# A change to a kernel

A Trainium2 kernel in raw Bass. Each change is traced through the code before it is run; then its result is given, and at the end why.

## The inputs

The reference program's inputs, by name, type and shape:

~~~text
L0_attn_x: float32 [4, 512, 128]
L0_attn_Wq: float32 [128, 128]
L0_attn_bq: float32 [128]
L0_attn_Wk: float32 [128, 128]
L0_attn_bk: float32 [128]
L0_attn_Wv: float32 [128, 128]
L0_attn_bv: float32 [128]
L0_ffn_W_enc: float32 [128, 256]
L0_ffn_b_enc: float32 [256]
L0_ffn_W_s2c: float32 [256, 64]
L0_ffn_b_s2c: float32 [64]
L0_ffn_Wr: float32 [64, 8]
L0_ffn_br: float32 [8]
L0_ffn_W1: float32 [8, 64, 128]
L0_ffn_b1: float32 [8, 128]
L0_ffn_W2: float32 [8, 128, 64]
L0_ffn_b2: float32 [8, 64]
L0_ffn_W_c2s: float32 [64, 256]
L0_ffn_b_c2s: float32 [256]
L0_ffn_W_dec: float32 [256, 128]
L0_ffn_b_dec: float32 [128]
L0_ffn_ln_g: float32 [128]
L0_ffn_ln_b: float32 [128]
~~~

## The kernel

This version passes the check below. Parts that the changes do not touch are left out, as marked.

~~~python
from contextlib import ExitStack
import concourse.bass as bass
from concourse import mybir
ALU = mybir.AluOpType
ACT = mybir.ActivationFunctionType
AX_X = mybir.AxisListType.X
F32 = mybir.dt.float32
BF16 = mybir.dt.bfloat16
U32 = mybir.dt.uint32
P = 128
EPS = 1e-5
WARM_UP = 6
# ... lines 13 to 18 left out
):
    B, S, D = x.shape
    H = W_enc.shape[1]
    M = W_s2c.shape[1]
    E = Wr.shape[1]
    EH = W1.shape[2]
    T = S // P
    TH = T // 2
    SH = S // 2
    HC = H // P
    assert D == P and EH == P and M == 64 and E == 8 and T * D == 512 and HC == 2
    SCALE = float(D) ** -0.5
    R_ENC, R_C2S, R_B1 = 0, HC, 2 * HC
    R_S2C = R_B1 + E
# ... lines 33 to 38 stand in the diff
            return ctx.enter_context(nc.sbuf_tensor(name, shape, dt))
        def psum(name, shape):
            return ctx.enter_context(nc.psum_tensor(name, shape, F32))
        def sem(name):
            return ctx.enter_context(nc.semaphore(name))
# ... lines 44 to 95 left out
        z_squares = sb("z_squares", [P, TH, D])
        z_square_sum = sb("z_square_sum", [P, TH])
        g_all = sb("g_all", [P, D])
# ... lines 99 to 114 stand in the diff
        spikes = sb("spikes", [P, 2, HC, S])
        cont = sb("cont", [P, 2, SH])
# ... lines 117 to 137 left out
        zn = sb("zn", [P, 2, T, D])
        LN_X, LN_ATT, LN_MID, LN_DEC, LN_Z = range(5)
        HALVES = [(0, TH), (TH, T)]
# ... lines 141 to 148 left out
        def parts_done(n, b, i):
            return sum(len(parts(n, k)) for k in range(b)) + i + 1
        stats = sb("stats", [P, 5, 2, T, 6])
        mean_var = sb("mean_var", [P, 5, 2, T, 2])
        eps_term = sb("eps_term", [P, 2, T])
        var_eps = sb("var_eps", [P, 5, 2, T])
# ... lines 155 to 157 left out
        warm = sb("warm", [P, 1])
        zeros = sb("zeros", [P, 4 * P], BF16)
# ... lines 160 to 167 stand in the diff
            return [(ps_a, 0, S)] if b else [(ps_o[:, 0], 0, SH), (ps_o[:, 1], SH, S)]
        def cont_bank(b):
# ... lines 170 to 175 stand in the diff
            return ps_c if b == 0 else ps_o
        HIDDEN_BANKS = [(ps_s, ps_c, ps_s, ps_c), (ps_s, ps_c, ps_o, ps_s), (ps_o, ps_s, ps_c, ps_o)]
# ... lines 178 to 182 left out
        def spikes2_bank(b, h, c):
            return (ps_s if b == B - 1 and c else ps_c)[:, h, c * SH:(c + 1) * SH]
        def token_halves(ap):
            return ap.rearrange("p (h s) -> p h s", h=2)
        def decoded_bank(b, t):
# ... lines 188 to 194 stand in the diff
        def c2s_done(b, c):
            return b + 1 + (c if b == B - 1 else 0)
        def scaled_bank(h):
            return ps_o[:, 1] if h else ps_a
# ... lines 199 to 206 left out
        d_w1 = sem("d_w1")
        d_w2 = sem("d_w2")
# ... lines 209 to 214 stand in the diff
        d_out = sem("d_out")
        g_zero = sem("g_zero")
# ... lines 217 to 222 stand in the diff
        g_rstd = [sem(f"g_rstd{n}") for n in range(5)]
        g_mean = sem("g_mean")
        g_out = sem("g_out")
# ... lines 226 to 239 left out
        pe_o = sem("pe_o")
# ... lines 241 to 252 left out
        a_wa = sem("a_wa")
        a_y = sem("a_y")
# ... lines 255 to 260 stand in the diff
        a_cont = sem("a_cont")
        a_e2 = sem("a_e2")
        a_moe = sem("a_moe")
        a_c2s = sem("a_c2s")
        a_dec_square = sem("a_dec_square")
# ... lines 266 to 276 left out
        v_stats = [sem(f"v_stats{n}") for n in range(5)]
        v_mv = [sem(f"v_mv{n}") for n in range(5)]
# ... lines 279 to 284 stand in the diff
        v_logit = sem("v_logit")
        v_top = sem("v_top")
# ... lines 287 to 290 left out
        v_gated = sem("v_gated")
        v_z1 = sem("v_z1")
# ... lines 293 to 299 left out
        def _(sp):
# ... lines 301 to 321 left out
            for half in range(2):
                sp.dma_start(w1[half * M:(half + 1) * M], W1.rearrange("e m h -> m e h")).then_inc(d_w1, 16)
            sp.dma_start(x_in[:, 2], x_dram[2]).then_inc(d_x[2][0], 16)
            for half in range(2):
                sp.dma_start(w_c2s[half * M:(half + 1) * M], W_c2s).then_inc(d_c2s, 16)
            sp.dma_start(g_all[:, :], ln_g.partition_broadcast(P)).then_inc(d_ln, 16)
            sp.dma_start(b_all[:, :], ln_b.partition_broadcast(P)).then_inc(d_ln, 16)
            sp.dma_start(x_in[:, 3], x_dram[3]).then_inc(d_x[3][0], 16)
            def store(b, i):
                t0, t1 = parts(LN_Z, b)[i]
                if b == 1:
# ... lines 333 to 340 stand in the diff
                    sp.wait_ge(pe_moe, b - 1)
                else:
                    sp.wait_ge(g_zero_rows, 4)
                sp.dma_start(gateT[0:E, b % 2], gates_dram[b].ap()).then_inc(d_gateT[b % 2], 16)
                for j, (e0, e1) in enumerate(FETCHES):
                    sp.dma_start(gate_all[:, b % 2, e0:e1],
# ... lines 347 to 352 left out
            sp.wait_ge(d_out, 16 * parts_done(LN_Z, B - 1, 1))
        @block.gpsimd
        def _(pool):
# ... lines 356 to 361 left out
                                    pattern=[[-1, P]], channel_multiplier=1).then_inc(g_const, 1)
            nc.gpsimd.affine_select(out=centre[:, :], in_=centre[:, :], compare_op=ALU.not_equal, fill=1.0 - 1.0 / P,
# ... lines 364 to 369 stand in the diff
                pool.wait_ge(v_veps[n], parts_done(n, b, i))
                nc.gpsimd.tensor_tensor(rstd[part], var_eps[part], minus_half[:, t0:t1], ALU.pow).then_inc(g_rstd[n], 1)
            def minus_means(b):
                pool.wait_ge(g_rstd[LN_Z], b + 1)
                pool.wait_ge(v_mean, 1)
                nc.gpsimd.tensor_tensor(mean_rstd[:, b % 2], minus_mean[:, b % 2], rstd[:, LN_Z, b % 2],
# ... lines 376 to 382 stand in the diff
            nc.gpsimd.memset(ones_bf[:, :], 1.0).then_inc(g_ones, 1)
            for h in range(2):
                inverse_std(LN_X, 1, h)
            pool.wait_ge(d_s2c, 16)
            nc.gpsimd.tensor_scalar(w_s2c[:, :, :], w_s2c_raw[:, :, :], 0.5, None, ALU.mult).then_inc(g_s2c, 1)
# ... lines 388 to 399 left out
            for m in (1, 2):
                for h in range(2):
                    inverse_std(LN_ATT, m, h)
                    inverse_std(LN_MID, m, h)
            pool.wait_ge(v_wdec, 8)
            pool.wait_ge(v_bdec, 1)
            pool.wait_ge(d_ln, 32)
# ... lines 407 to 412 stand in the diff
            nc.gpsimd.tensor_tensor(b_z_rest[:, :], b_z[:, :], b_z_hi[:, :], ALU.subtract).then_inc(g_bz, 1)
# ... lines 414 to 419 left out
            nc.gpsimd.tensor_copy(b_z_stack[32:33], b_z_mid[32:33]).then_inc(g_bz, 1)
# ... lines 421 to 431 stand in the diff
            inverse_std(LN_Z, 1, 0)
            minus_means(1)
            z_add(1)
            inverse_std(LN_DEC, 2, 0)
            inverse_std(LN_Z, 2, 0)
            inverse_std(LN_DEC, B - 1, 0)
# ... lines 438 to 441 left out
        def _(act):
            def w_out():
                act.wait_ge(pe_wqk, 1)
                act.wait_ge(d_qk_bias, 32)
                for i in range(2):
                    nc.scalar.activation(w_qkT[:, i], ps_c[:, 0, i * D:(i + 1) * D], ACT.Identity,
                                         bias=b_qk[:, i:i + 1], scale=float(P)).then_inc(a_wqk, 1)
            def w_a_out():
                act.wait_ge(pe_wa, 1)
                nc.scalar.activation(w_a[:, :], ps_c[:, 1, 0:D], ACT.Identity, scale=SCALE / P ** 2).then_inc(a_wa, 1)
            def xnT_out(b, halves=(0, 1)):
                for i, (bank, s0, s1) in enumerate(xnT_halves(b)):
                    if i not in halves:
                        continue
                    act.wait_ge(pe_xnT, b + i + (b > 0) + 1)
                    if b == 0:
                        act.wait_ge(g_ones, 1)
                    nc.scalar.activation(xnT[:, b % 2, s0:s1], bank[:, s0:s1], ACT.Identity,
                                         bias=ones[:, 0:1]).then_inc(a_xnT, 1)
# ... lines 461 to 483 stand in the diff
                nc.scalar.activation(hT[:, b % 2], ps_a[:, :], ACT.Identity).then_inc(a_hT, 1)
            def spike(b, c):
                act.wait_ge(pe_enc, HC * b + c + 1)
                nc.scalar.activation(spikes[:, b % 2, c], enc_bank(b, c), ACT.Tanh,
                                     bias=bias_half[:, c:c + 1], scale=0.5).then_inc(a_enc, 1)
            def cont_out(b):
                act.wait_ge(pe_cont, b + 1)
                if b == 0:
                    act.wait_ge(v_bcont, 1)
                nc.scalar.activation(cont[:, b % 2], cont_bank(b)[:, 0:SH], ACT.Identity, bias=b_cont[:, :]).then_inc(a_cont, 1)
            def second_exp(b):
                act.wait_ge(v_diff, b + 1)
                nc.scalar.activation(e2[:, b % 2], top_diff[:, b % 2], ACT.Exp).then_inc(a_e2, 1)
            def gate_out(b):
                act.wait_ge(v_gate_blocks, b + 1)
                act.dma_start(gates_dram[b].ap().rearrange("e (t j r) -> j (e t) r", t=T, r=32),
                              gate_blocks[:, b % 2]).then_inc(d_gate_out[b], 16)
            def moe_out(b):
                act.wait_ge(pe_moe, b + 1)
                nc.scalar.activation(moeT[:, b % 2], ps_t[:, 0:SH], ACT.Identity).then_inc(a_moe, 1)
            def spike2(b, c):
                act.wait_ge(pe_c2s, c2s_done(b, c))
                nc.scalar.activation(spikes2[:, b % 2, c].rearrange("p (h s) -> p h s", h=2),
                                     ps_c[:, :, c * SH:(c + 1) * SH], ACT.Tanh,
                                     bias=bias_half[:, HC + c:HC + c + 1], scale=0.5).then_inc(a_c2s, 1)
# ... lines 509 to 513 left out
            def dec_square(b, i):
                if b >= 2:
                    act.wait_ge(pe_dec, parts_done(LN_DEC, b, i))
                else:
                    act.wait_ge(v_z1, parts_done(LN_DEC, b, i))
                for t in range(*parts(LN_DEC, b)[i]):
                    nc.scalar.activation(dec_squares[:, b % 2, t], decoded(b, t), ACT.Square,
                                         accum_out=dec_square_sum[:, b % 2, t:t + 1]).then_inc(a_dec_square, 1)
# ... lines 522 to 569 left out
            spike(0, 1)
            xnT_out(2)
            attn_squares(1, 1)
            y_out(2)
            cont_out(0)
            exps(2, 0)
# ... lines 576 to 617 stand in the diff
            for c in range(HC):
                spike2(1, c)
            spike(3, 0)
            spike(3, 1)
            gate_out(2)
            cont_out(3)
# ... lines 624 to 640 left out
        def _(pe):
# ... lines 642 to 673 left out
            def project_y(b):
                if b == 0:
                    pe.wait_ge(a_wa, 1)
                for i, (bank, s0, s1) in enumerate(y_halves(b)):
                    pe.wait_ge(a_xnT, b + i + (b > 0) + 1)
                    nc.tensor.matmul(bank[:, s0:s1], w_a[:, :], xnT[:, b % 2, s0:s1],
                                     start=True, stop=True).then_inc(pe_y, 1)
            def project_v(b):
                if b == 0:
                    pe.wait_ge(v_wv, 3)
                    pe.wait_ge(a_y, 2)
                else:
                    pe.wait_ge(a_y, b + 2)
                for t in range(T):
                    mm = nc.tensor.matmul((ps_a if b else ps_o[:, 1])[:, t * P:(t + 1) * P],
                                          xnT[:, b % 2, t * P:(t + 1) * P], wv[:, :], start=True, stop=True)
                mm.then_inc(pe_v, 1)
            def scores(b, t):
# ... lines 692 to 699 left out
                if b == B - 1 and t < 2:
                    pe.wait_ge(v_gated, 6)
                elif T * b + t >= 2:
                    pe.wait_ge(a_exp, T * b + t - 1)
                nc.tensor.matmul(ps_s[:, t % 2], yT[:, b % 2, t * P:(t + 1) * P], xnT[:, b % 2],
                                 start=True, stop=True).then_inc(pe_s, 1)
            def turn_probs(b, t):
                pe.wait_ge(a_exp, T * b + t + 1)
                if T * b + t >= 1:
# ... lines 709 to 716 stand in the diff
                mm.then_inc(pe_pT, 1)
            def attend(b, t):
                pe.wait_ge(a_pT, T * b + t + 1)
                if t == 0:
# ... lines 721 to 733 stand in the diff
                    pe.wait_ge(a_v, b + 2)
# ... lines 735 to 742 stand in the diff
            def encode(b, c):
                pe.wait_ge(a_hT, b + 1)
                if c == 0:
                    if b == 0:
# ... lines 747 to 754 stand in the diff
                                 start=True, stop=True).then_inc(pe_enc, 1)
            def to_cont(b):
                if b == 0:
                    pe.wait_ge(a_pT, 2 * T)
                elif b == 1:
                    pe.wait_ge(a_v, B)
                else:
                    pe.wait_ge(a_hT, B)
                for c in range(HC):
                    pe.wait_ge(a_enc, HC * b + c + 1)
                    for h in range(2):
                        mm = nc.tensor.matmul(cont_bank(b)[h * M:(h + 1) * M, 0:SH], w_s2c[:, c],
# ... lines 767 to 769 left out
            def route(b):
                pe.wait_ge(a_cont, b + 1)
                if b == 0:
                    pe.wait_ge(d_router, 48)
                for u in range(TH):
                    for h in range(2):
                        half = slice(h * M, (h + 1) * M)
                        mm = nc.tensor.matmul(logit_banks(b)[:, h, u * E:(u + 1) * E],
                                              cont[half, b % 2, u * P:(u + 1) * P], w_r[half, :], start=True, stop=True)
                mm.then_inc(pe_logit, 1)
            def hidden_pair(b, p):
# ... lines 781 to 787 stand in the diff
                    if p >= 2:
                        pe.wait_ge(v_gated, E * b + 2 * (p - 1))
                elif b == 2:
                    if p == 0:
                        pe.wait_ge(v_gated, E + 6)
                    elif p == 1:
                        pe.wait_ge(a_c2s, HC * b)
                        pe.wait_ge(v_z1, parts_done(LN_DEC, 1, 1))
                        pe.wait_ge(a_dec_square, T * b)
                    elif p == 2:
                        pe.wait_ge(v_logit, B)
                    else:
                        pe.wait_ge(v_gated, E * b + 2)
                elif p == 2:
                    pe.wait_ge(a_c2s, HC * b)
                else:
                    pe.wait_ge(v_gated, {0: E * 2 + 6, 1: E * 3, 3: E * 3 + 2}[p])
                for e in range(2 * p, 2 * p + 2):
                    for h in range(2):
                        half = slice(h * M, (h + 1) * M)
                        mm = nc.tensor.matmul(hidden_banks(b, e)[:, h], w1[half, e], cont[half, b % 2],
                                              start=True, stop=True)
                mm.then_inc(pe_h, 1)
            def expert_biases(b):
                pe.wait_ge(d_gateT[b % 2], 16 * (b // 2 + 1))
# ... lines 813 to 820 stand in the diff
                else:
                    pe.wait_ge(a_moe, b)
                for h in range(2):
                    nc.tensor.matmul(ps_t[h * M:(h + 1) * M, 0:SH], b2_plus[:, :], gateT[:, b % 2, h * SH:(h + 1) * SH],
                                     start=True, stop=False)
            def expert_out(b, e):
                pe.wait_ge(v_gated, E * b + e + 1)
                for h in range(2):
                    mm = nc.tensor.matmul(ps_t[h * M:(h + 1) * M, 0:SH], w2[:, e], gated[:, e, h * SH:(h + 1) * SH],
                                          start=False, stop=(e == E - 1))
                if e == E - 1:
                    mm.then_inc(pe_moe, 1)
            def to_spikes(b):
                pe.wait_ge(a_moe, b + 1)
                if b == 0:
                    pe.wait_ge(d_c2s, 32)
                for c in range(HC):
                    for h in range(2):
                        half = slice(h * M, (h + 1) * M)
                        mm = nc.tensor.matmul(spikes2_bank(b, h, c), w_c2s[half, c * P:(c + 1) * P],
                                              moeT[half, b % 2], start=True, stop=True)
                    if b == B - 1 or c == HC - 1:
                        mm.then_inc(pe_c2s, 1)
# ... lines 844 to 847 left out
            def decode_part(b, i):
                t0, t1 = parts(LN_DEC, b)[i]
                decode_bias(b, t0, t1)
                for c in range(HC):
                    pe.wait_ge(a_c2s, HC * b + HC * i + c + 1)
                    for t in range(t0, t1):
                        mm = nc.tensor.matmul(decoded(b, t), spikes2[:, b % 2, c, t * P:(t + 1) * P], w_dec[:, c],
                                              start=False, stop=(c == HC - 1 and t == t1 - 1))
                mm.then_inc(pe_dec, 1)
            def decode_scaled(h):
                b = B - 1
                t0, t1 = HALVES[h]
                if h == 0:
                    pe.wait_ge(g_bz, 7)
                    pe.wait_ge(v_z1, parts_done(LN_DEC, b - 1, 0))
                bank = scaled_bank(h)
                nc.tensor.matmul(bank[:, t0 * P:t1 * P].rearrange("p (t d) -> p t d", d=D), ones_bf[:, :],
                                 b_z_stack[:, :].unsqueeze(1).to_broadcast([P, t1 - t0, D]), start=True, stop=False)
                for t in range(t0, t1):
                    for c in range(HC):
                        mm = nc.tensor.matmul(bank[:, t * P:(t + 1) * P], spikes2[:, b % 2, c, t * P:(t + 1) * P],
                                              w_z[:, c], start=False, stop=(c == HC - 1 and t == t1 - 1))
                mm.then_inc(pe_scaled, 1)
            def decode(b, t):
                if b == 0 and t == 0:
# ... lines 873 to 880 stand in the diff
                        decode_bias(b, t0, t1)
                for c in range(HC):
                    mm = nc.tensor.matmul(decoded(b, t), spikes2[:, b % 2, c, t * P:(t + 1) * P], w_dec[:, c],
                                          start=False, stop=(last and c == HC - 1))
                if last:
                    mm.then_inc(pe_dec, 1)
# ... lines 887 to 931 left out
            for e in range(E):
                mm = nc.tensor.matmul(ps_c[0:E, 1, 0:M], b1_diag[:, e], w2[:, e], start=(e == 0), stop=(e == E - 1))
# ... lines 934 to 944 left out
            route(0)
            scores(2, 1)
            project_v(2)
            pe.wait_ge(v_wdec, 8)
            pe.wait_ge(v_logit, 1)
# ... lines 950 to 1004 stand in the diff
            expert_out(1, 6)
            expert_out(1, 7)
            route(2)
            hidden_pair(2, 0)
            to_spikes(1)
# ... lines 1010 to 1044 left out
        def _(dve):
# ... lines 1046 to 1056 left out
            def normed(n, b, i, source, result, done):
                t0, t1 = parts(n, b)[i]
                dve.wait_ge(g_rstd[n], parts_done(n, b, i))
                for t in range(t0, t1):
                    nc.vector.tensor_scalar(result(t), source(t), mean_var[:, n, b % 2, t, 0:1], inv(n, b, t),
                                            ALU.subtract, ALU.mult).then_inc(done, 1)
            def inv(n, b, t):
                return rstd[:, n, b % 2, t:t + 1]
# ... lines 1065 to 1067 left out
            def x_norm(b):
                for i in range(len(parts(LN_X, b))):
                    normed(LN_X, b, i, lambda t: x_in[:, b, t], lambda t: xn[:, b % 2, t], v_xn)
            def row_max(b, t):
                dve.wait_ge(pe_s, T * b + t + 1)
# ... lines 1073 to 1096 stand in the diff
                if b == 0:
                    dve.wait_ge(d_router, 48)
                nc.vector.tensor_tensor(logits[:, i].rearrange("p (r u) e -> p r u e", r=2),
                                        logit_banks(b)[:, :, 0:2 * E].rearrange("p r (u e) -> p r u e", u=2),
                                        br_all[:, :].unsqueeze(1).unsqueeze(1).to_broadcast([P, 2, 2, E]),
                                        ALU.add).then_inc(v_logit, 1)
                dve.wait_ge(v_logit, b + 1)
# ... lines 1104 to 1112 left out
            def router_weights(b):
# ... lines 1114 to 1143 left out
            def router_gates(b):
                router_weights(b)
                router_blocks(b)
            def gate_hidden(b, e):
                pair = (0, 2, 1, 3)[e // 2] if b == 2 else e // 2
                dve.wait_ge(pe_h, E // 2 * b + pair + 1)
                dve.wait_ge(d_gate_in[b % 2][FETCH_OF[e]], 16 * (b // 2 + 1))
                if e == 0 and b >= 1:
                    dve.wait_ge(pe_moe, b)
                nc.vector.scalar_tensor_tensor(token_halves(gated[:, e]), hidden_banks(b, e), b1_minus[:, e:e + 1],
                                               token_halves(gate_all[:, b % 2, e]),
                                               ALU.max, ALU.mult).then_inc(v_gated, 1)
            def dec_scale(b, i):
                t0, t1 = parts(LN_DEC, b)[i]
                if b >= 2:
                    dve.wait_ge(a_dec_square, T * b + t1)
                else:
                    dve.wait_ge(pe_dec, parts_done(LN_DEC, b, i))
                if b == 0:
                    dve.wait_ge(d_ln, 32)
                nc.vector.tensor_tensor(z1[:, b % 2, t0:t1],
                                        decoded_bank(b, t0)[:, t0 * P:t1 * P].rearrange("p (t d) -> p t d", d=D),
                                        g_all[:, :].unsqueeze(1).to_broadcast([P, t1 - t0, D]),
                                        ALU.mult).then_inc(v_z1, 1)
# ... lines 1168 to 1203 left out
            def z_last_var():
                dve.wait_ge(a_z_square, TH)
                nc.vector.tensor_scalar(var_eps[:, LN_Z, (B - 1) % 2, 0:TH], z_square_sum[:, :], 1.0 / D, EPS,
                                        ALU.mult, ALU.add).then_inc(v_veps[LN_Z], 1)
            def z_means(b, i):
                t0, t1 = parts(LN_Z, b)[i]
                nc.vector.tensor_scalar(minus_mean[:, b % 2, t0:t1], mean_var[:, LN_Z, b % 2, t0:t1, 0], -1.0, None,
                                        ALU.mult).then_inc(v_mean, 1)
            def z_centre(b):
                for t in range(T):
                    nc.vector.tensor_scalar(zn[:, b % 2, t], z[:, b % 2, t], mean_var[:, LN_Z, b % 2, t, 0:1], None,
                                            ALU.subtract).then_inc(v_zn, 1)
            def z_add(b, i):
                dve.wait_ge(g_rstd[LN_Z], parts_done(LN_Z, b, i))
# ... lines 1218 to 1224 stand in the diff
            x_stats(0, 1)
            x_norm(0)
# ... lines 1227 to 1231 left out
            nc.vector.tensor_scalar(wv[:, :], ps_s[:, 1, 0:D], wv_mean[:, 0:1], None, ALU.subtract).then_inc(v_wv, 1)
# ... lines 1233 to 1304 left out
            mid_stats(2, 1)
            gate_hidden(0, 4)
            gate_hidden(0, 5)
            mid_norm(2, 1)
            gate_hidden(0, 6)
# ... lines 1310 to 1315 stand in the diff
            nc.vector.tensor_tensor(b_dec_rest[:, :], b_dec_sum[:, :], b_dec_hi[:, :], ALU.subtract).then_inc(v_bdec, 1)
            dve.wait_ge(v_bdec, 3)
            nc.vector.tensor_copy(b_dec_mid[:, :], b_dec_rest[:, :]).then_inc(v_bdec, 1)
            dve.wait_ge(v_bdec, 4)
            nc.vector.tensor_copy(b_dec_stack[0:1], b_dec_hi[0:1]).then_inc(v_bdec, 1)
# ... lines 1321 to 1341 stand in the diff
            mid_norm(3, 1)
            gate_hidden(1, 6)
            gate_hidden(1, 7)
# ... lines 1345 to 1405 left out
~~~

## The check

Each version is built for the chip and then run in the instruction-level simulator with its race detector on. The run must end, and the outputs must be finite and agree with the reference within bounds. A version can fail by a data race, a semaphore race, a deadlock, NaN or inf, wrong values, a read of memory that it has not written, or a refusal by the build. The simulator fills memory that was never written with NaN and refuses most reads of bytes that still belong to an earlier tile.

## Change 1, to the kernel above

~~~diff
--- before.py
+++ after.py
@@ -33,6 +33,7 @@
     ROWS = R_S2C + 1
     x_dram = x.rearrange("b (p t) d -> b p t d", t=T)
     out_dram = out.rearrange("b (p t) d -> b p t d", t=T)
+    v_dram = nc.dram_tensor("v_last", [P, T * (D + 1)], F32)
     gates_dram = [nc.dram_tensor(f"gates{b}", [E, S], F32) for b in range(B)]
     with ExitStack() as ctx:
         def sb(name, shape, dt=F32):
@@ -99,16 +100,19 @@
         b_all = sb("b_all", [P, D])
         x_in = sb("x_in", [P, B, T, D])
         x_mid = sb("x_mid", [P, B, T, D])
-        x_out = sb("x_out", [P, B, T, D])
         xn = sb("xn", [P, 2, T, D])
         xnT = sb("xnT", [P, 2, S])
         yT = sb("yT", [P, 2, S])
-        v = sb("v", [P, 2, T, D])
+        v = sb("v", [P, 2, T, D + 1])
         neg_max = sb("neg_max", [P, 2, T])
         prob_sum = sb("prob_sum", [P, 2, T])
         probs = sb("probs", [P, 2, T, S])
         probsT = sb("probsT", [P, 2, T, T, P])
+        blocks = probsT[:, (B - 1) % 2].rearrange("p t a (b r) -> p (t a) b r", r=32)
+        v_all = sb("v_all", [P, T, T, D + 1])
+        att = sb("att", [P, T, D + 1])
         squares = sb("squares", [P, 2, T, D])
+        mid_square_sum = sb("mid_square_sum", [P, T])
         square_sum = sb("square_sum", [P, 2, T])
         hn = sb("hn", [P, 2, T, D])
         hT = sb("hT", [P, 2, S])
@@ -160,8 +164,8 @@
         ps_s = psum("ps_s", [P, 2, S])
         ps_t = psum("ps_t", [P, S])
         ps_a = psum("ps_a", [P, S])
-        ps_o = psum("ps_o", [P, 2, S])
-        ps_c = psum("ps_c", [P, 2, S])
+        ps_oc = psum("ps_oc", [P, 4, S])
+        ps_o, ps_c = ps_oc[:, 0:2], ps_oc[:, 2:4]
         def xnT_halves(b):
             return [(ps_a, 0, S)] if b else [(ps_a, 0, SH), (ps_t, SH, S)]
         def y_halves(b):
@@ -170,6 +174,8 @@
             return ps_a if b else ps_t
         def attn_out(t):
             return ps_o[:, t // TH, t % TH * P:(t % TH + 1) * P]
+        def attended(b, t):
+            return att[:, t, 0:D] if b == B - 1 else attn_out(t)
         def enc_bank(b, c):
             return (ps_c if b == 0 else ps_o)[:, c]
         def logit_banks(b):
@@ -188,7 +194,7 @@
             if b == B - 1:
                 return ps_o[:, 0] if t >= TH else ps_t
             if b != 1:
-                return ps_a
+                return ps_a if b else ps_t
             return ps_t if t < TH else ps_c[:, 0]
         def decoded(b, t):
             return decoded_bank(b, t)[:, t * P:(t + 1) * P]
@@ -209,6 +215,8 @@
         d_c2s = sem("d_c2s")
         d_dec = sem("d_dec")
         d_ln = sem("d_ln")
+        d_v_out = sem("d_v_out")
+        d_v_all = sem("d_v_all")
         d_gateT = [sem(f"d_gateT{i}") for i in range(2)]
         d_gate_out = [sem(f"d_gate_out{b}") for b in range(B)]
         d_gate_in = [[sem(f"d_gate_in{i}{j}") for j in range(len(FETCHES))] for i in range(2)]
@@ -217,6 +225,7 @@
         g_const = sem("g_const")
         g_centre = sem("g_centre")
         g_ones = sem("g_ones")
+        g_v_ones = sem("g_v_ones")
         g_s2c = sem("g_s2c")
         g_zero_rows = sem("g_zero_rows")
         g_warm = sem("g_warm")
@@ -255,6 +264,8 @@
         a_v = sem("a_v")
         a_exp = sem("a_exp")
         a_pT = sem("a_pT")
+        a_att = sem("a_att")
+        a_mid_square = sem("a_mid_square")
         a_square = sem("a_square")
         a_hT = sem("a_hT")
         a_enc = sem("a_enc")
@@ -279,6 +290,7 @@
         v_veps = [sem(f"v_veps{n}") for n in range(5)]
         v_xn = sem("v_xn")
         v_max = sem("v_max")
+        v_blocks = sem("v_blocks")
         v_epst = sem("v_epst")
         v_mid = sem("v_mid")
         v_hn = sem("v_hn")
@@ -333,8 +345,16 @@
                     sp.wait_ge(g_out, 1)
                 else:
                     sp.wait_ge(v_out, T * (b // 2) + t1 + (T if b == B - 1 else 0))
-                sp.dma_start(out_dram[b, :, t0:t1], x_out[:, b, t0:t1]).then_inc(d_out, 16)
+                sp.dma_start(out_dram[b, :, t0:t1], x_in[:, b, t0:t1]).then_inc(d_out, 16)
             for b in range(B):
+                if b == 1:
+                    sp.wait_ge(g_v_ones, 1)
+                    sp.wait_ge(a_v, B)
+                    sp.dma_start(v_dram.ap(), v[:, (B - 1) % 2].rearrange("p t d -> p (t d)")).then_inc(d_v_out, 16)
+                    sp.wait_ge(d_v_out, 16)
+                    for i in range(T):
+                        sp.dma_start(v_all[32 * i:32 * (i + 1)].rearrange("a j t d -> a j (t d)"),
+                                     v_dram.ap().rearrange("(j a) x -> a j x", j=T)).then_inc(d_v_all, 16)
                 sp.wait_ge(d_gate_out[b], 16)
                 if b >= 2:
                     sp.wait_ge(v_gated, E * (b - 1))
@@ -364,6 +384,7 @@
                                     base=0, pattern=[[-1, P]], channel_multiplier=1).then_inc(g_centre, 1)
             nc.gpsimd.memset(inv_row[:, :], 1.0 / P).then_inc(g_centre, 1)
             nc.gpsimd.memset(ones[:, :], 1.0).then_inc(g_ones, 1)
+            nc.gpsimd.memset(v[:, (B - 1) % 2, :, D:D + 1], 1.0).then_inc(g_v_ones, 1)
             def inverse_std(n, b, i):
                 t0, t1 = parts(n, b)[i]
                 part = (slice(None), n, b % 2, slice(t0, t1))
@@ -376,7 +397,7 @@
                                         ALU.mult).then_inc(g_mean, 1)
             def z_add(b):
                 pool.wait_ge(a_zn, T)
-                nc.gpsimd.tensor_tensor(x_out[:, b], zn[:, b % 2], x_mid[:, b], ALU.add).then_inc(g_out, 1)
+                nc.gpsimd.tensor_tensor(x_in[:, b], zn[:, b % 2], x_mid[:, b], ALU.add).then_inc(g_out, 1)
             pool.wait_ge(g_const, 1)
             for h in range(2):
                 inverse_std(LN_X, 0, h)
@@ -407,6 +428,11 @@
             nc.gpsimd.tensor_tensor(w_scaled[:, :, :], w_dec[:, :, :],
                                     g_all[:, :].unsqueeze(1).to_broadcast([P, HC, D]), ALU.mult).then_inc(g_scaled, 1)
             nc.gpsimd.tensor_tensor(b_scaled[:, :], b_dec_sum[:, :], g_all[:, :], ALU.mult).then_inc(g_scaled, 1)
+            inverse_std(LN_ATT, 3, 0)
+            inverse_std(LN_ATT, 3, 1)
+            inverse_std(LN_MID, 3, 0)
+            inverse_std(LN_DEC, 0, 0)
+            inverse_std(LN_MID, 3, 1)
             pool.wait_ge(v_scaled, 2 * (HC + 2) + HC + 2)
             nc.gpsimd.tensor_copy(b_z_hi[:, :], b_z[:, :]).then_inc(g_bz, 1)
             pool.wait_ge(g_bz, 1)
@@ -421,11 +447,6 @@
             pool.wait_ge(g_bz, 6)
             nc.gpsimd.tensor_tensor(b_z_stack[64:65], b_z_rest[64:65], b_z_mid[64:65], ALU.subtract).then_inc(g_bz, 1)
             pool.wait_ge(g_bz, 7)
-            inverse_std(LN_ATT, 3, 0)
-            inverse_std(LN_MID, 3, 0)
-            inverse_std(LN_ATT, 3, 1)
-            inverse_std(LN_DEC, 0, 0)
-            inverse_std(LN_MID, 3, 1)
             inverse_std(LN_Z, 0, 0)
             inverse_std(LN_DEC, 1, 0)
             inverse_std(LN_DEC, 1, 1)
@@ -461,23 +482,41 @@
             def y_out(b):
                 for i, (bank, s0, s1) in enumerate(y_halves(b)):
                     act.wait_ge(pe_y, b + i + (b > 0) + 1)
-                    nc.scalar.activation(yT[:, b % 2, s0:s1], bank[:, s0:s1], ACT.Identity).then_inc(a_y, 1)
+                    if b < B - 1:
+                        nc.scalar.activation(yT[:, b % 2, s0:s1], bank[:, s0:s1], ACT.Identity).then_inc(a_y, 1)
+                    else:
+                        nc.scalar.activation(yT[:, b % 2].rearrange("d (t i r) -> d i t r", t=T, i=T),
+                                             bank[:, :].rearrange("d (i t r) -> d i t r", i=T, t=T),
+                                             ACT.Identity).then_inc(a_y, 1)
             def values_out(b):
                 act.wait_ge(pe_v, b + 1)
-                nc.scalar.activation(v[:, b % 2], (ps_a[:, :] if b else ps_o[:, 1]).rearrange("p (t d) -> p t d", t=T),
+                nc.scalar.activation(v[:, b % 2, :, 0:D], (ps_a[:, :] if b else ps_o[:, 1]).rearrange("p (t d) -> p t d", t=T),
                                      ACT.Identity).then_inc(a_v, 1)
             def exps(b, t):
                 act.wait_ge(v_max, T * b + t + 1)
                 nc.scalar.activation(probs[:, b % 2, t], ps_s[:, t % 2], ACT.Exp, bias=neg_max[:, b % 2, t:t + 1],
-                                     accum_out=prob_sum[:, b % 2, t:t + 1]).then_inc(a_exp, 1)
+                                     accum_out=prob_sum[:, b % 2, t:t + 1] if b < B - 1 else None).then_inc(a_exp, 1)
             def pT_out(b, t):
                 act.wait_ge(pe_pT, T * b + t + 1)
                 nc.scalar.activation(probsT[:, b % 2, t], ps_t[:, :].rearrange("p (k q) -> p k q", k=T),
                                      ACT.Identity).then_inc(a_pT, 1)
+            def att_out():
+                act.wait_ge(pe_o, 2 * B - 1)
+                nc.scalar.activation(att[:, :, :], ps_oc[:, :, 0:D + 1], ACT.Identity).then_inc(a_att, 1)
+            def mid_square(h):
+                b = B - 1
+                act.wait_ge(v_mid, T * b + TH * (h + 1))
+                for t in range(TH * h, TH * (h + 1)):
+                    nc.scalar.activation(squares[:, b % 2, t], x_mid[:, b, t], ACT.Square, scale=-1.0,
+                                         bias=mean_var[:, LN_X, b % 2, t, 0:1],
+                                         accum_out=mid_square_sum[:, t:t + 1]).then_inc(a_mid_square, 1)
             def attn_squares(b, h):
-                act.wait_ge(pe_o, 2 * b + h + 1)
+                if b < B - 1:
+                    act.wait_ge(pe_o, 2 * b + h + 1)
+                else:
+                    act.wait_ge(a_att, 1)
                 for t in range(TH * h, TH * (h + 1)):
-                    nc.scalar.activation(squares[:, b % 2, t], attn_out(t), ACT.Square,
+                    nc.scalar.activation(squares[:, b % 2, t], attended(b, t), ACT.Square,
                                          accum_out=square_sum[:, b % 2, t:t + 1]).then_inc(a_square, 1)
             def hT_out(b):
                 act.wait_ge(pe_hT, b + 1)
@@ -576,42 +615,41 @@
             second_exp(0)
             exps(2, 1)
             values_out(2)
-            for b in range(2):
-                n, m = b + 1, b + 2
-                more = m + 1 < B
-                if not more:
-                    for c in range(HC):
-                        spike2(b - 1, c)
-                pT_out(m, 0)
-                if not more:
-                    second_exp(b)
-                exps(m, 2)
-                pT_out(m, 1)
-                hT_out(n)
-                gate_out(b)
-                exps(m, 3)
-                pT_out(m, 2)
-                attn_squares(m, 0)
-                if more:
-                    xnT_out(m + 1)
-                pT_out(m, 3)
-                if more:
-                    y_out(m + 1)
-                attn_squares(m, 1)
-                if more:
-                    values_out(m + 1)
-                else:
-                    dec_square(b - 1, 0)
-                spike(n, 0)
-                spike(n, 1)
-                if more:
-                    exps(m + 1, 0)
-                    exps(m + 1, 1)
-                else:
-                    hT_out(3)
-                if more:
-                    moe_out(b)
-                    cont_out(n)
+            pT_out(2, 0)
+            exps(2, 2)
+            pT_out(2, 1)
+            hT_out(1)
+            gate_out(0)
+            exps(2, 3)
+            pT_out(2, 2)
+            attn_squares(2, 0)
+            xnT_out(3)
+            pT_out(2, 3)
+            y_out(3)
+            attn_squares(2, 1)
+            values_out(3)
+            spike(1, 0)
+            spike(1, 1)
+            exps(3, 0)
+            exps(3, 1)
+            cont_out(1)
+            moe_out(0)
+            second_exp(1)
+            spike2(0, 0)
+            exps(3, 2)
+            spike2(0, 1)
+            exps(3, 3)
+            gate_out(1)
+            hT_out(2)
+            dec_square(0, 0)
+            att_out()
+            attn_squares(3, 0)
+            attn_squares(3, 1)
+            mid_square(0)
+            mid_square(1)
+            spike(2, 0)
+            spike(2, 1)
+            hT_out(3)
             cont_out(2)
             moe_out(1)
             second_exp(2)
@@ -709,8 +747,6 @@
                     pe.wait_ge(a_pT, T * b + t)
                 if t == 0 and b == 2:
                     pe.wait_ge(a_cont, 1)
-                if t == 0 and b == B - 1:
-                    pe.wait_ge(a_moe, 1)
                 for k in range(T):
                     mm = nc.tensor.transpose(ps_t[:, k * P:(k + 1) * P], probs[:, b % 2, t, k * P:(k + 1) * P],
                                              ident[:, :])
@@ -721,13 +757,24 @@
                     pe.wait_ge(a_v, b + 1)
                 if b >= 1 and t % TH == 0:
                     pe.wait_ge(v_mid, T * (b - 1) + t + TH)
-                if b == B - 1 and t == 0:
-                    pe.wait_ge(v_logit, B - 2)
                 for k in range(T):
-                    mm = nc.tensor.matmul(attn_out(t), probsT[:, b % 2, t, k], v[:, b % 2, k],
+                    mm = nc.tensor.matmul(attn_out(t), probsT[:, b % 2, t, k], v[:, b % 2, k, 0:D],
                                           start=(k == 0), stop=(k == T - 1))
                 if t % TH == TH - 1:
                     mm.then_inc(pe_o, 1)
+            def attend_last():
+                pe.wait_ge(v_blocks, T)
+                pe.wait_ge(d_v_all, 16 * T)
+                pe.wait_ge(v_mid, T * (B - 1))
+                pe.wait_ge(v_logit, 2)
+                pe.wait_ge(a_c2s, HC)
+                pe.wait_ge(v_gated, E)
+                for j in range(S // 32):
+                    for i in range(T):
+                        rows = slice(32 * i, 32 * (i + 1))
+                        mm = nc.tensor.matmul(ps_oc[:, i, 0:D + 1], blocks[rows, j].rearrange("p t r -> p (t r)"),
+                                              v_all[rows, j % T, j // T], start=(j == 0), stop=(j == S // 32 - 1))
+                mm.then_inc(pe_o, 1)
             def turn_h(b):
                 pe.wait_ge(v_hn, T * (b + 1))
                 if b < 2:
@@ -735,8 +782,7 @@
                 elif b == 2:
                     pe.wait_ge(a_cont, b)
                 else:
-                    pe.wait_ge(v_z1, 1)
-                    pe.wait_ge(a_dec_square, T)
+                    pe.wait_ge(a_hT, 3)
                 for t in range(T):
                     mm = nc.tensor.transpose(ps_a[:, t * P:(t + 1) * P], hn[:, b % 2, t], ident[:, :])
                 mm.then_inc(pe_hT, 1)
@@ -747,8 +793,10 @@
                         pe.wait_ge(d_enc, 16)
                         pe.wait_ge(v_bias, 1)
                         pe.wait_ge(v_b2, 1)
-                    elif b < B - 1:
+                    elif b == 1:
                         pe.wait_ge(v_mid, T * (b + 2))
+                    elif b == 2:
+                        pe.wait_ge(a_att, 1)
                     else:
                         pe.wait_ge(v_logit, B - 1)
                 nc.tensor.matmul(enc_bank(b, c), w_enc[:, c * P:(c + 1) * P], hT[:, b % 2],
@@ -781,7 +829,11 @@
                 if b == 0 and p == 0:
                     pe.wait_ge(d_w1, 32)
                 if b < 2:
+                    if b == 1:
+                        pe.wait_ge(a_exp, T * B)
                     if p == 1:
+                        if b == 1:
+                            pe.wait_ge(a_att, 1)
                         pe.wait_ge(v_bdec, 1)
                         pe.wait_ge(v_logit, b + 1)
                         pe.wait_ge(a_c2s, HC * b)
@@ -813,8 +865,11 @@
                 if b == 0:
                     pe.wait_ge(v_b2, 1)
                     pe.wait_ge(d_w2, 32)
-                if b + 2 < B:
-                    pe.wait_ge(a_pT, T * (b + 3))
+                if b == 0:
+                    pe.wait_ge(a_pT, T * 3)
+                elif b == 1:
+                    pe.wait_ge(v_z1, 1)
+                    pe.wait_ge(a_dec_square, T)
                 elif b == 2:
                     pe.wait_ge(v_z1, parts_done(LN_DEC, 1, 0))
                     pe.wait_ge(a_dec_square, T + TH)
@@ -873,8 +928,6 @@
                     pe.wait_ge(v_bdec, 7)
                 if t == 0:
                     pe.wait_ge(a_c2s, HC * (b + 1))
-                if b == 0 and t == 0:
-                    pe.wait_ge(a_hT, 3)
                 last = any(t == t1 - 1 for _, t1 in parts(LN_DEC, b))
                 for t0, t1 in parts(LN_DEC, b):
                     if t == t0:
@@ -950,55 +1003,54 @@
             for c in range(HC):
                 mm = nc.tensor.matmul(ps_c[:, 0, 0:D], ones[:, :], w_dec[:, c], start=(c == 0), stop=(c == HC - 1))
             mm.then_inc(pe_bdec, 1)
-            for b in range(2):
-                n, m = b + 1, b + 2
-                more = m + 1 < B
-                if not more:
-                    turn_h(n)
-                turn_probs(m, 0)
-                scores(m, 2)
-                attend(m, 0)
-                turn_probs(m, 1)
-                if more:
-                    turn_h(n)
-                scores(m, 3)
-                attend(m, 1)
-                turn_probs(m, 2)
-                if more:
-                    turn_x(m + 1)
-                else:
-                    decode(b - 1, 0)
-                    decode(b - 1, 1)
-                attend(m, 2)
-                turn_probs(m, 3)
-                if more:
-                    project_y(m + 1)
-                else:
-                    decode(b - 1, 2)
-                    decode(b - 1, 3)
-                attend(m, 3)
-                if more:
-                    project_v(m + 1)
-                hidden_pair(b, 0)
-                hidden_pair(b, 1)
-                expert_biases(b)
-                for e in range(4):
-                    expert_out(b, e)
-                hidden_pair(b, 2)
-                hidden_pair(b, 3)
-                encode(n, 0)
-                encode(n, 1)
-                if more:
-                    scores(m + 1, 0)
-                    scores(m + 1, 1)
-                else:
-                    turn_h(3)
-                if more:
-                    for e in range(4, E):
-                        expert_out(b, e)
-                    to_cont(n)
-                    to_spikes(b)
-                    route(n)
+            turn_probs(2, 0)
+            scores(2, 2)
+            attend(2, 0)
+            turn_probs(2, 1)
+            turn_h(1)
+            scores(2, 3)
+            attend(2, 1)
+            turn_probs(2, 2)
+            turn_x(3)
+            attend(2, 2)
+            turn_probs(2, 3)
+            project_y(3)
+            attend(2, 3)
+            project_v(3)
+            hidden_pair(0, 0)
+            hidden_pair(0, 1)
+            expert_biases(0)
+            for e in range(4):
+                expert_out(0, e)
+            hidden_pair(0, 2)
+            hidden_pair(0, 3)
+            encode(1, 0)
+            encode(1, 1)
+            scores(3, 0)
+            scores(3, 1)
+            to_cont(1)
+            expert_out(0, 4)
+            expert_out(0, 5)
+            route(1)
+            expert_out(0, 6)
+            expert_out(0, 7)
+            scores(3, 2)
+            to_spikes(0)
+            scores(3, 3)
+            turn_h(2)
+            for t in range(T):
+                decode(0, t)
+            attend_last()
+            hidden_pair(1, 0)
+            hidden_pair(1, 1)
+            expert_biases(1)
+            for e in range(4):
+                expert_out(1, e)
+            hidden_pair(1, 2)
+            hidden_pair(1, 3)
+            encode(2, 0)
+            encode(2, 1)
+            turn_h(3)
             expert_out(1, 4)
             expert_out(1, 5)
             to_cont(2)
@@ -1073,24 +1125,44 @@
                 nc.vector.tensor_reduce(neg_max[:, b % 2, t:t + 1], ps_s[:, t % 2], AX_X, ALU.max,
                                         negate=True).then_inc(v_max, 1)
             def attn_var(b, h):
-                dve.wait_ge(a_exp, T * b + TH * (h + 1))
                 part = slice(TH * h, TH * (h + 1))
-                nc.vector.scalar_tensor_tensor(eps_term[:, b % 2, part], prob_sum[:, b % 2, part], EPS,
-                                               prob_sum[:, b % 2, part], ALU.mult, ALU.mult).then_inc(v_epst, 1)
+                if b < B - 1:
+                    dve.wait_ge(a_exp, T * b + TH * (h + 1))
+                    sums = prob_sum[:, b % 2, part]
+                else:
+                    dve.wait_ge(a_att, 1)
+                    sums = att[:, part, D]
+                nc.vector.scalar_tensor_tensor(eps_term[:, b % 2, part], sums, EPS, sums,
+                                               ALU.mult, ALU.mult).then_inc(v_epst, 1)
                 dve.wait_ge(v_epst, 2 * b + h + 1)
                 dve.wait_ge(a_square, T * b + TH * (h + 1))
                 nc.vector.scalar_tensor_tensor(var_eps[:, LN_ATT, b % 2, part], square_sum[:, b % 2, part], 1.0 / D,
                                                eps_term[:, b % 2, part], ALU.mult,
                                                ALU.add).then_inc(v_veps[LN_ATT], 1)
-            def mid_stats(b, h):
+            def turn_blocks(t):
+                dve.wait_ge(a_exp, T * (B - 1) + t + 1)
+                dve.wait_ge(pe_o, 4)
+                nc.vector.transpose(blocks[:, :, t], probs[:, (B - 1) % 2, t]).then_inc(v_blocks, 1)
+            def mid_add(b, h):
                 dve.wait_ge(g_rstd[LN_ATT], parts_done(LN_ATT, b, h))
                 for t in range(TH * h, TH * (h + 1)):
-                    nc.vector.scalar_tensor_tensor(x_mid[:, b, t], attn_out(t), inv(LN_ATT, b, t), x_in[:, b, t],
+                    nc.vector.scalar_tensor_tensor(x_mid[:, b, t], attended(b, t), inv(LN_ATT, b, t), x_in[:, b, t],
                                                    ALU.mult, ALU.add).then_inc(v_mid, 1)
+            def mid_var(h):
+                part = slice(TH * h, TH * (h + 1))
+                dve.wait_ge(a_mid_square, TH * (h + 1))
+                nc.vector.tensor_scalar(var_eps[:, LN_MID, (B - 1) % 2, part], mid_square_sum[:, part], 1.0 / D, EPS,
+                                        ALU.mult, ALU.add).then_inc(v_veps[LN_MID], 1)
+            def mid_stats(b, h):
+                mid_add(b, h)
                 dve.wait_ge(v_mid, T * b + TH * (h + 1))
                 statistics(LN_MID, b, h, lambda t: x_mid[:, b, t])
             def mid_norm(b, h):
-                normed(LN_MID, b, h, lambda t: x_mid[:, b, t], lambda t: hn[:, b % 2, t], v_hn)
+                dve.wait_ge(g_rstd[LN_MID], parts_done(LN_MID, b, h))
+                for t in range(TH * h, TH * (h + 1)):
+                    nc.vector.tensor_scalar(hn[:, b % 2, t], x_mid[:, b, t],
+                                            mean_var[:, LN_MID if b < B - 1 else LN_X, b % 2, t, 0:1], inv(LN_MID, b, t),
+                                            ALU.subtract, ALU.mult).then_inc(v_hn, 1)
             def router_top(b):
                 i = b % 2
                 dve.wait_ge(pe_logit, b + 1)
@@ -1218,7 +1290,7 @@
                 for t in range(*parts(LN_Z, b)[i]):
                     if b < B - 1:
                         dve.wait_ge(v_zn, T * (b // 2) + t + 1)
-                    nc.vector.scalar_tensor_tensor(x_out[:, b, t], (zn if b < B - 1 else z)[:, b % 2, t], inv(LN_Z, b, t),
+                    nc.vector.scalar_tensor_tensor(x_in[:, b, t], (zn if b < B - 1 else z)[:, b % 2, t], inv(LN_Z, b, t),
                                                    x_mid[:, b, t], ALU.mult, ALU.add).then_inc(v_out, 1)
             nc.vector.memset(zeros[:, :], 0.0).then_inc(v_zeros, 1)
             x_stats(0, 0)
@@ -1310,6 +1382,8 @@
             gate_hidden(0, 7)
             row_max(3, 0)
             row_max(3, 1)
+            turn_blocks(0)
+            turn_blocks(1)
             dve.wait_ge(v_bdec, 1)
             nc.vector.tensor_copy(b_dec_hi[:, :], b_dec_sum[:, :]).then_inc(v_bdec, 1)
             dve.wait_ge(v_bdec, 2)
@@ -1321,21 +1395,27 @@
             nc.vector.tensor_copy(b_dec_stack[32:33], b_dec_mid[32:33]).then_inc(v_bdec, 1)
             nc.vector.tensor_tensor(b_dec_stack[64:65], b_dec_rest[64:65], b_dec_mid[64:65], ALU.subtract).then_inc(
                 v_bdec, 1)
-            scaled_weights()
             router_top(1)
             router_index(1)
+            router_weights(1)
             row_max(3, 2)
-            router_gates(1)
+            router_blocks(1)
             row_max(3, 3)
+            turn_blocks(2)
+            turn_blocks(3)
+            scaled_weights()
             attn_var(3, 0)
-            mid_stats(3, 0)
             dec_scale(0, 0)
+            mid_add(3, 0)
+            attn_var(3, 1)
             gate_hidden(1, 0)
-            attn_var(3, 1)
-            for e in range(1, 4):
-                gate_hidden(1, e)
+            gate_hidden(1, 1)
+            mid_add(3, 1)
+            gate_hidden(1, 2)
+            mid_var(0)
+            gate_hidden(1, 3)
             dec_var(0, 0)
-            mid_stats(3, 1)
+            mid_var(1)
             mid_norm(3, 0)
             gate_hidden(1, 4)
             gate_hidden(1, 5)
~~~

### Trace

1. The diff in order, no judgement.
   - DRAM `v_dram` [128, 516]. `x_out` is dropped. `v` widens to D+1. New `blocks` view of `probsT[:, 1]`, `v_all`, `att`, `mid_square_sum`.
   - `ps_o` and `ps_c` become halves of `ps_oc` [P, 4, S]. `attended` is added. `decoded_bank(0, t)` moves from `ps_a` to `ps_t`.
   - Semaphores `d_v_out`, `d_v_all`, `g_v_ones`, `a_att`, `a_mid_square`, `v_blocks`.
   - SP: stores read `x_in`; at b = 1, `v` goes out to DRAM and returns as `v_all`.
   - Pool: memset of the ones column; `z_add` writes `x_in`; five `inverse_std` calls move ahead of the `v_scaled` wait.
   - ACT: permuted `y_out(3)`, `att_out`, `mid_square`, `attn_squares(3, h)` from `att`; the loop is unrolled in a new order.
   - PE: `attend_last`, changed waits in `turn_probs`, `attend`, `turn_h`, `encode`, `hidden_pair`, `expert_biases` and `decode`, new order.
   - DVE: `attn_var(3, h)` waits `a_att`; `turn_blocks`, `mid_add`, `mid_var`, `mid_norm` change; new order.

2. Space. `x_out` frees 4·4·128·4 = 8192 B per partition. Added: `v` 32, `v_all` 4·4·129·4 = 8256, `att` 2064, `mid_square_sum` 16. Net growth is 2176 B. The full total cannot be formed from the printed lines. PSUM stays the same: four banks before, four in `ps_oc`.

3. Does the block algebra hold? `turn_blocks(t)` puts probs[32i+r, t, 32j+a] at blocks[32i+a, j, t, r]. Key 32j+a has token tile j//4 and partition 32(j%4)+a. The DMA places v partition 32j'+a at `v_all[32i+a, j']`, so `v_all[rows, j % T, j // T]` matches for j = 0, 6 and 15 (tile 0/part 0, tile 1/part 64, tile 3/part 96). The permuted `y_out` makes score tile t, partition 32i+r, the token 128i+32t+r; the output lands in partition 32t+r of bank i. Consistent.

4. Do the four row tiles of `attend_last` collide? Row tile i writes only `ps_oc[:, i, 0:129]`, bank i. The Trainium skill's PSUM page forbids different row tiles in one bank at one time; here each has its own. Each bank starts its accumulation once, at j = 0. No conflict.

5. Who used those banks before? Attention of batch 2: `v_mid` ≥ 12. Logits of batch 1 in `ps_o`: `v_logit` ≥ 2. Batch 0's spikes in `ps_c`: `a_c2s` ≥ 2. Hidden pair (0,3) in `ps_c`: `v_gated` ≥ 8. All waits stand in `attend_last`.

6. `v` and its copy. `values_out(3)` writes 0:D, the memset writes column D, and SP waits `g_v_ones` 1 and `a_v` 4. The reload waits `d_v_out` 16; PE waits `d_v_all` 64, the total of four DMAs. `probsT[:, 1]` was last read by `attend(1, ·)`, closed by `pe_o` ≥ 4.

7. Bank moves. `decode(0, t)` in `ps_t` follows `to_spikes(0)`, which waits `a_moe` 1, so the batch 0 expert sum was evacuated. `expert_biases(1)` then waits `v_z1` 1 and `a_dec_square` 4. `turn_h(2)` waits `a_cont` 2 and `turn_h(3)` waits `a_hT` 3 for `ps_a`. `hidden_pair(1, 0)` waits `a_exp` 16 for `ps_s`; `hidden_pair(1, 1)` and `encode(2, 0)` wait `a_att` 1. Covered.

8. `mid_norm(3)` takes the mean from LN_X slot 1. The attention term carries v rows centred by `wv_mean`, so the mean of `x_mid` equals that of `x_in`. `mid_square` computes (mean − x)². Sound.

9. Now the order of the new waits around `att_out`. PE reaches `attend_last` after `decode(0, 0..3)`. It needs `v_blocks` 4 from DVE, and DVE does `turn_blocks(3)` before `scaled_weights()`, so the count can arrive. `pe_o` then becomes 6 + 1 = 7, which is `2 * B - 1`.

10. The ACT stream at that point:
    `hT_out(2)`, `dec_square(0, 0)`, `att_out()`, `attn_squares(3, 0)`.
    With b = 0, `dec_square` takes the else branch: `act.wait_ge(v_z1, parts_done(LN_DEC, b, i))`, and `parts_done` gives 0 + 0 + 1 = 1. So ACT stands at `v_z1` ≥ 1 before it may issue `att_out`.

11. Who increments `v_z1` first? `dec_scale(0, 0)` on DVE, `.then_inc(v_z1, 1)`. The DVE stream is:
    `turn_blocks(3)`, `scaled_weights()`, `attn_var(3, 0)`, `dec_scale(0, 0)`, `mid_add(3, 0)`.
    With b = 3, `attn_var` takes the new branch `dve.wait_ge(a_att, 1)`, and further on `dve.wait_ge(a_square, T * b + TH * (h + 1))` = 14.

12. Can `a_att` come from elsewhere? Its only printed increment is in `att_out`, behind `dec_square(0, 0)` on ACT. Can `v_z1` reach 1 earlier? Batch 0 is decoded first, in `decode(0, t)`, and its z1 write is the `dec_scale(0, 0)` call above. Lines 1168 to 1203 are left out, but a `v_z1` increment ahead of batch 0's own scaling would also make the count 1 in `dec_square` and `expert_biases(1)` name the wrong event, so none is indicated.

13. The values at rest: ACT waits `v_z1` ≥ 1 with `v_z1` = 0; DVE waits `a_att` ≥ 1 with `a_att` = 0. Each engine's stream runs its waits in program order, so neither can pass its own. PE finishes `attend_last` and `hidden_pair(1, 0)` (`a_exp` is 16), then stops at `a_att` 1 in `hidden_pair(1, 1)`. Pool waits `v_veps[LN_ATT]` for batch 3. Before the change, `attn_squares(3, 0)` and `(3, 1)` preceded `dec_square(0, 0)` on ACT and `attn_var` needed nothing later, so no cycle existed.

14. Does the Pool reorder matter as well? It runs ATT 3,0; ATT 3,1; MID 3,0; DEC 0,0; MID 3,1, which matches the DVE order `attn_var` twice, `mid_var(0)`, `dec_var(0, 0)`, `mid_var(1)`. No second cycle there.

15. Weighing: the algebra, banks and DRAM round trip hold. The cycle `dec_square(0, 0)` → `v_z1` → `dec_scale(0, 0)` behind `attn_var(3, 0)` → `a_att` → `att_out` behind `dec_square(0, 0)` is independent of timing and arises on every schedule. The forecast is a hang with ACT and DVE waiting on each other.

Verdict before the run: it deadlocks (chance of passing: 3 in 100).

### Result

The version deadlocked.

~~~text
DeadlockException: Deadlock detected!
simulate(): machine quiescent with 30 timeline(s) still parked — deadlock:
  core 0 I-105: parked on SemWait { wait: SyncWait { sync_type: semaphore, id: 123, ant_name: Some("d_gate_out2"), wait_mode: sem_ge_imm, wait_value: Some(16), wait_reg: None }, receive_overhead_ns: 0 }
  core 0 I-1630: parked on SemWait { wait: SyncWait { sync_type: semaphore, id: 183, ant_name: Some("a_att"), wait_mode: sem_ge_imm, wait_value: Some(1), wait_reg: None }, receive_overhead_ns: 7 }
  core 0 I-206: parked on SemWait { wait: SyncWait { sync_type: semaphore, id: 215, ant_name: Some("v_veps1"), wait_mode: sem_ge_imm, wait_value: Some(7), wait_reg: None }, receive_overhead_ns: 35 }
[cut]
~~~

## Trying a fix

Steps 10 to 13 found it. The shown `a_att` wait for 1 is DVE's or PE's; the cut message names no engine. `v_veps1` at 7 is Pool's `inverse_std(LN_ATT, 3, 0)`, behind DVE. `d_gate_out2` at 16 is SP's, behind ACT's `gate_out(2)`.

~~~diff
--- before.py
+++ after.py
@@ -1405,6 +1405,6 @@
             turn_blocks(3)
             scaled_weights()
+            dec_scale(0, 0)
             attn_var(3, 0)
-            dec_scale(0, 0)
             mid_add(3, 0)
             attn_var(3, 1)
~~~

`dec_scale(0, 0)` needs `pe_dec` 1 and `d_ln` 32. PE decodes batch 0 before `attend_last`, so `v_z1` reaches 1 without `a_att`; ACT then reaches `att_out`, which frees `attn_var(3, 0)`. No count or space changes, and `ps_t` is still read in turn by DVE and ACT. The remaining risk is a race or a second wait cycle that the hang hid; the printed later waits show none. Chance of passing: 87 in 100.

The patched version passed the check.

The run confirms that raising `v_z1` ahead of the `a_att` wait clears the hang, and it shows no second fault; the patched version was not run on a chip. The patch cures the cycle and keeps all of the change's work. `att_out()` still stands behind `dec_square(0, 0)`, so it still depends on `dec_scale(0, 0)`. Moving `dec_square(0, 0)` behind `attn_squares(3, 0)` on ACT is another place, untested.

## Why change 1 failed

The code decides this case. Each engine meets its own waits in program order, so a count must not be raised behind a wait that needs that same count, through any chain of queues. Before the change, `attn_var(3, 0)` waited only for exponentials, for squares and for DVE's own `v_epst`, and ACT issued the exponentials and squares ahead of `dec_square(0, 0)`. A chip would hang too: the Trainium skill's page on debugging hangs names unsatisfiable semaphore waits as a cause.

The trace in hindsight. The forecast was right, and for the right cause; steps 10 to 13 decided it. The message agrees with step 13 on the `a_att` wait and on Pool at the attention variance. Step 12 rests partly on left-out lines: it infers that no earlier `v_z1` increment exists. The deadlock, and a repair that only moves `dec_scale(0, 0)`, settle that doubt. Steps 3 to 8 and 14 found no fault in algebra, banks, DRAM round trip and Pool order; the patched version keeps these lines, and the check objected to none of them. No second fault showed.

To carry over. When a change reorders an in-order queue or adds a wait, follow the semaphore of each new or moved wait to its producer and list every wait ahead of the producer on its queue. Then check that none of those counts is raised behind the first wait, directly or through other queues, as `v_z1` was behind `a_att`.
